# A change to a kernel

A Trainium2 kernel in Tile. Each change is traced through the code before it is run; then its result is given, and at the end why.

## The inputs

From the reference program:

~~~python
kernel_name = 'mk_xattn_ffn_d2_seqx_r4_4a0068'
~~~

The reference program's inputs, by name, type and shape:

~~~text
x: float32 [16, 256, 256]
ctx_1024: float32 [16, 256, 256]
mask_Bx1xSxS2_ik1: int32 [16, 1, 256, 256]
L0_xattn_W_out: float32 [256, 256]
L0_xattn_b_out: float32 [256]
L0_ffn_w1: float32 [1024, 256]
L0_ffn_b1: float32 [1024]
L0_ffn_w2: float32 [256, 1024]
L0_ffn_b2: float32 [256]
L1_xattn_Wq: float32 [256, 256]
L1_xattn_bq: float32 [256]
L1_xattn_Wk: float32 [256, 256]
L1_xattn_bk: float32 [256]
L1_xattn_Wv: float32 [256, 256]
L1_xattn_bv: float32 [256]
L1_xattn_Wo: float32 [256, 256]
L1_xattn_bo: float32 [256]
L1_ffn_Wfc_s: float32 [256, 1024]
L1_ffn_bfc_s: float32 [1024]
L1_ffn_Wproj_s: float32 [1024, 256]
L1_ffn_bproj_s: float32 [256]
L1_ffn_Wr: float32 [256, 8]
L1_ffn_Wfc: float32 [8, 256, 1024]
L1_ffn_bfc: float32 [8, 1024]
L1_ffn_Wproj: float32 [8, 1024, 256]
L1_ffn_bproj: float32 [8, 256]
~~~

## The kernel

This version passes the check below. Parts that the changes do not touch are left out, as marked.

~~~python
from contextlib import ExitStack
import concourse.bass as bass
import concourse.tile as tile
from concourse import bass_isa, mybir
from concourse._compat import with_exitstack
from concourse.masks import make_identity
F32 = mybir.dt.float32
BF16 = mybir.dt.bfloat16
I32 = mybir.dt.int32
U32 = mybir.dt.uint32
AF = mybir.ActivationFunctionType
ALU = mybir.AluOpType
AX = mybir.AxisListType
PSUM = bass.MemoryType.PSUM
DRAM = bass.MemoryType.DRAM
P = 128
LN_EPS = 1e-5
Q_EPS = 1e-8
MAGIC = 12582912.0
MASKED = -(2.0**62) * 1.359375
@with_exitstack
def tile_kernel(ctx: ExitStack, tc: tile.TileContext, io: dict, out: bass.AP):
    nc = tc.nc
    x_d, ctx_d, mask_d = io["x"], io["ctx_1024"], io["mask_Bx1xSxS2_ik1"]
    B, S, D = x_d.shape
    H, HD = 16, 16
    DC = D // P
    QT = S // P
    NT = B * QT
    F = io["L0_ffn_w1"].shape[0]
    FC = F // P
    NE = io["L1_ffn_Wr"].shape[1]
    TB = 4
    NB = NT // TB
    BPB = TB // QT
    TOPK = 6
    scale = 1.0 / float(D) ** 0.5
    big = ctx.enter_context(tc.tile_pool(name="big", bufs=1))
    const = ctx.enter_context(tc.tile_pool(name="const", bufs=1))
    small = ctx.enter_context(tc.tile_pool(name="small", bufs=4))
    until_moe = ctx.enter_context(ExitStack())
    early = until_moe.enter_context(tc.tile_pool(name="early", bufs=1, side="right"))
    kx = until_moe.enter_context(tc.tile_pool(name="kx", bufs=3, side="right"))
    dram = ctx.enter_context(tc.tile_pool(name="dram", bufs=1, space=DRAM))
    x = big.tile([P, NT, D], F32, tag="x", name="x")
    warm = const.tile([P, 1], F32, name="warm")
    def load_x(b0, b1):
        for b in range(b0, min(b1, B)):
            nc.sync.dma_start(
                x[:, b * QT : (b + 1) * QT, :], x_d[b].rearrange("(t p) d -> p t d", p=P)
            )
    load_x(0, 1)
    ident = const.tile([P, P], F32, name="ident")
    make_identity(nc, ident)
    ones16 = const.tile([P, P], BF16, name="ones16")
    nc.vector.memset(ones16, 1.0)
    ident16 = const.tile([P, P], BF16, name="ident16")
    nc.scalar.copy(ident16, ident)
    ones = const.tile([P, P], F32, name="ones")
    nc.vector.memset(ones, 1.0)
    ST = 256
    HT = ST // 2
    NPAIR = 2 * NT * P
    NF = -(-(NPAIR - NE * (ST - 1)) // ST)
    NH = (NPAIR + NE * (HT - 1)) // HT - 2 * NF
    MT = NF + NH
    tile_at = [2 * j if j < NF else NF + j for j in range(MT)]
    NCLR = -(-(2 * NF + NH) // 2)
    woutT = early.tile([P, DC, D], F32, name="woutT")
    w1T = early.tile([P, DC, F], BF16, name="w1T")
    w2T = early.tile([P, FC, D], BF16, name="w2T")
    sw1 = early.tile([P, FC], F32, name="sw1")
    def ln_stats(mv, t):
        st = small.tile([P, 6], F32, tag="bn", name=f"bn_{t}")
        nc.vector.bn_stats(st, x[:, t, :])
        nc.vector.bn_aggr(mv[:, t, :], st)
    def ln_rstd(rstd, mv, t0, n, who, by=1.0):
        ve = small.tile([P, n], F32, tag="ve", name=f"ve_{who}_{t0}")
        nc.vector.tensor_scalar(ve, mv[:, t0 : t0 + n, 1], LN_EPS, None, ALU.add)
        first = small.tile([P, n], I32, tag="r0", name=f"r0_{who}_{t0}")
        nc.vector.tensor_scalar(first, ve.bitcast(I32), -0.5, float(0x5F3759DF), ALU.mult, ALU.add)
        y = first.bitcast(F32)
        for i in range(3):
            last = i == 2
            k = by if last else 1.0
            u = small.tile([P, n], F32, tag="r1", name=f"r1_{who}_{t0}_{i}")
            nc.vector.tensor_mul(u, y, y)
            nc.vector.scalar_tensor_tensor(u, u, -0.5 * k, ve, ALU.mult, ALU.mult)
            z = rstd[:, t0 : t0 + n] if last else y
            nc.vector.scalar_tensor_tensor(z, u, 1.5 * k, y, ALU.add, ALU.mult)
    def ln_apply(dst, mv, rstd, t):
        nc.vector.tensor_scalar(
            dst, x[:, t, :], mv[:, t, 0:1], rstd[:, t : t + 1], ALU.subtract, ALU.mult
        )
    def new_stats(who):
        mv = const.tile([P, NT, 2], F32, tag="mv_" + who, name="mv_" + who)
        rstd = const.tile([P, NT], F32, tag="rstd_" + who, name="rstd_" + who)
        return mv, rstd
    mv0, rstd0 = new_stats("0")
    mv1, rstd1 = new_stats("1")
    mv2, rstd2 = new_stats("2")
    mv3, rstd3 = new_stats("3")
    rmax1 = early.tile([P, NT], F32, name="rmax1")
    wkq = early.tile([P, DC, D], F32, name="wkq")
    wvo = early.tile([P, DC, D], F32, name="wvo")
    bkq = early.tile([P, DC], F32, name="bkq")
    kbq = early.tile([P, DC], F32, name="kbq")
    bvo3 = early.tile([P, D], BF16, name="bvo3")
    csum = early.tile([P, DC, B], F32, name="csum")
    with tc.tile_pool(name="pa", bufs=2) as pa, tc.tile_pool(
        name="ps_w", bufs=3, space=PSUM
    ) as ps_w, tc.tile_pool(name="ps_o", bufs=1, space=PSUM) as ps_o, tc.tile_pool(
        name="ps_m", bufs=1, space=PSUM
    ) as ps_m, tc.manual_schedule(engines={mybir.EngineType.PE}):
        def mtile(shape, name, dtype=F32):
            return ps_m.tile(shape, dtype, tag="m", name=name)
        def columns():
            bt = mtile([P, n_rows], "bt")
            nc.tensor.transpose(bt, brows, ident[:n_rows, :n_rows])
            nc.scalar.copy(bcol, bt)
            yield
        def prep_wout():
            wraw = pa.tile([P, DC, D], F32, tag="wout", bufs=1, name="wout_raw")
            nc.gpsimd.dma_start(wraw, io["L0_xattn_W_out"].rearrange("(c p) d -> p c d", p=P))
            yield
            for ec in range(DC):
                tp = mtile([P, DC, P], f"wo_t{ec}")
                for dc in range(DC):
                    nc.tensor.transpose(tp[:, dc, :], wraw[:, ec, dc * P : (dc + 1) * P], ident)
                nc.scalar.copy(woutT[:, :, ec * P : (ec + 1) * P], tp)
                yield
        integers = {}
        def quant_weight(w_d, s, who):
            n_out, n_in = w_d.shape
            oc_n = n_out // P
            step = max(512 // n_in, 1)
            w = pa.tile([P, oc_n, n_in], F32, tag="wraw", bufs=1, name="w_" + who)
            nc.gpsimd.dma_start(w, w_d.rearrange("(c p) d -> p c d", p=P))
            yield
            for c in range(0, oc_n, step):
                nc.vector.tensor_reduce(
                    s[:, c : c + step],
                    w[:, c : c + step, :],
                    axis=AX.X,
                    op=ALU.max,
                    apply_absolute_value=True,
                )
                yield
            nc.vector.tensor_scalar(s, s, Q_EPS, 1.0 / 127.0, ALU.max, ALU.mult)
            r = small.tile([P, oc_n], F32, tag="wr" + who, bufs=1, name="r_" + who)
            nc.vector.reciprocal(r, s)
            for c in range(0, oc_n, step):
                for i in range(c, c + step):
                    nc.vector.tensor_scalar(
                        w[:, i, :], w[:, i, :], r[:, i : i + 1], MAGIC, ALU.mult, ALU.add
# ... lines 156 to 159 left out
                yield
            while who == "w2" and "w1_turned" not in integers:
                yield
            q = pa.tile([P, oc_n, n_in], BF16, tag="wq", bufs=1, name="q_" + who)
# ... lines 164 to 171 left out
        def turn_weight(wT, who):
            while who not in integers:
                yield
            q = integers[who]
# ... lines 176 to 188 left out
        sw2 = early.tile([P, DC], F32, name="sw2")
        def turned(w, wT, who):
            for ec in range(DC):
                tp = mtile([P, DC, P], f"{who}_t{ec}")
                for c in range(DC):
                    nc.tensor.transpose(tp[:, c, :], w[:, c, ec * P : (ec + 1) * P], ident)
                nc.scalar.copy(wT[:, ec, :], tp.rearrange("p c q -> p (c q)"))
                yield
        def product(dst, aT, b_):
# ... lines 198 to 208 left out
            yield
        def by_vector(dst, aT, at):
            pw = mtile([P, DC], dst.name + "_p")
            for c in range(DC):
                for ec in range(DC):
                    nc.tensor.matmul(
                        pw[:, c : c + 1],
                        aT[:, ec, c * P : (c + 1) * P],
                        bcol[:, at + ec : at + ec + 1],
                        start=(ec == 0),
                        stop=(ec == DC - 1),
# ... lines 220 to 222 left out
        def pair_weights():
            wT = [
                pa.tile([P, DC, D], F32, tag="turned", bufs=2, name=f"turned{i}") for i in range(2)
# ... lines 226 to 231 left out
            wvT = pa.tile([P, DC, D], F32, tag="turned", bufs=2, name="turned2")
            bvb = pa.tile([P, DC, P], F32, tag="dg", bufs=1, name="bvb")
# ... lines 234 to 243 left out
            left = pa.tile([P, D], F32, tag="bvo", bufs=1, name="bvo")
            nc.vector.tensor_tensor(left, pw, bo_row, ALU.add)
            nc.vector.memset(bvo3, 0.0)
            for i in range(3):
                part = pa.tile([P, D], BF16, tag="bvo_part", bufs=1, name=f"bvo_part{i}")
# ... lines 249 to 253 left out
        def background():
            yield from prep_wout()
            yield from columns()
            yield from pair_weights()
            yield from turn_weight(w1T, "w1")
            yield from turn_weight(w2T, "w2")
        def integer_weights():
            yield from quant_weight(io["L0_ffn_w1"], sw1, "w1")
            yield from quant_weight(io["L0_ffn_w2"], sw2, "w2")
        def stats0(b0, b1):
            t0, t1 = b0 * QT, b1 * QT
            for t in range(t0, t1):
                ln_stats(mv0, t)
            ln_rstd(rstd0, mv0, t0, t1 - t0, "0", scale)
        def stats_ahead():
            yield
            yield
            for b0, b1 in [(3, 4)] + [(b, b + 2) for b in range(4, B, 2)]:
                for b in range(b0, b1):
                    for t in range(b * QT, (b + 1) * QT):
                        ln_stats(mv0, t)
                    yield
                ln_rstd(rstd0, mv0, b0 * QT, (b1 - b0) * QT, "0", scale)
                yield
                for _ in range(0 if b0 == 3 else 5):
                    yield
        G = H // 4
        HP = 32
        cxps = [pa.tile([P, QT, H, HP], F32, tag=f"cxp{i}", bufs=1, name=f"cxp{i}") for i in range(4)]
        qps = [pa.tile([P, QT, H, HP], F32, tag=f"qp{i}", bufs=1, name=f"qp{i}") for i in range(2)]
        def clear_context(t_, eng):
            eng.memset(t_, 0.0)
            for g in range(G):
                eng.memset(t_[:, :, 4 * g : 4 * g + 4, HD + g : HD + g + 1], 1.0)
            eng.memset(t_[:, :, :, HD + G : HD + G + 1], 1.0)
# ... lines 289 to 291 left out
        mxcs = [pa.tile([P, QT, 4, HP], F32, tag=f"mxc{i}", bufs=1, name=f"mxc{i}") for i in range(2)]
# ... lines 293 to 305 left out
        def clear_slots(j0, j1, after):
            with tc.issue_after(after):
                for j in range(j0, min(j1, NCLR)):
                    nc.gpsimd.dma_start(
                        xs_d[j * ST : (j + 1) * ST, :].rearrange("(t p) d -> p t d", p=P), zero
                    )
        seqs, fetched = {}, {}
        order = {}
        def behind():
            return tc.issue_after(order["last"])
        def fetch(b):
            cx = pa.tile([P, QT, D], F32, tag="cx", bufs=2, name=f"cx{b}")
            nc.sync.dma_start(cx, ctx_d[b].rearrange("(t p) d -> p t d", p=P))
            mi = pa.tile([P, QT, S], I32, tag="mi", name=f"mi{b}")
            nc.sync.dma_start(mi, mask_d[b, 0].rearrange("(t p) k -> p t k", p=P))
            fetched[b] = cx, mi
        def prep(b):
            if b not in fetched:
                fetch(b)
            cx, mi = fetched.pop(b)
# ... lines 326 to 335 left out
            mb = pa.tile([P, QT, S], BF16, tag="mb", bufs=3, name=f"mb{b}")
# ... lines 337 to 346 left out
            if b == 0:
                order["last"] = last.ins
            with behind():
                nc.vector.tensor_scalar(mb, mi, 0.0, MASKED, ALU.is_equal, ALU.mult)
            if b > 1 and b + 2 < B:
                fetch(b + 2)
            kT = pa.tile([P, G, S], F32, tag="kT", bufs=3, name=f"kT{b}")
            qT = pa.tile([P, G, S], F32, tag="qT", bufs=3, name=f"qT{b}")
            mbT = pa.tile([P, QT, S], BF16, tag="mbT", bufs=3, name=f"mbT{b}")
            mx = small.tile([P, QT, H], F32, tag="mx", name=f"mx{b}")
# ... lines 357 to 379 left out
        def largest(b, r):
            pr = seqs[b]
            qt, gp = divmod(r, 2)
            sps = [ps_w.tile([P, 2, 2, S], F32, tag="w", name=f"sp{b}_{r}_{j}") for j in range(2)]
# ... lines 384 to 393 left out
            for j in range(4):
                for g in range(2):
                    h = 4 * (2 * gp + g) + j
                    junk = pa.tile([P, S], BF16, tag="junk", name=f"junk{b}_{r}_{h}")
                    order["last"] = nc.vector.tensor_tensor_reduce(
                        out=junk,
                        in0=sps[j // 2][:, j % 2, g, :],
# ... lines 401 to 407 left out
        def shift(b):
            pr = seqs[b]
            mxc = mxcs[b % 2]
            if b < 2:
                nc.gpsimd.memset(mxc, 0.0)
            with tc.high_priority():
                nc.vector.tensor_scalar(
                    mxc[:, :, :, HD : HD + G],
# ... lines 416 to 421 left out
            for t in range(QT):
                nc.tensor.transpose(
                    tp[:, t, :], mxc[:, t].rearrange("p j c -> p (j c)"), ident
                )
            with tc.high_priority():
                for gs in (slice(0, 1), slice(1, G)) if b == 0 else (slice(0, G),):
                    to = pr["qT"][:, gs, :]
# ... lines 429 to 434 left out
            if b == 0:
                order["last"] = done
            yield
        def weights(b, g, pTs):
            pr = seqs[b]
            tps = [ps_w.tile([P, 2, QT, S], F32, tag="w", name=f"st{b}_{g}_{i}") for i in range(2)]
# ... lines 441 to 461 left out
            for i in range(2):
                pT = pa.tile([P, 2, QT, S], F32, tag="pT", bufs=4, name=f"pT{b}_{g}_{i}")
# ... lines 464 to 466 left out
        def values(b, g, pTs):
            pr = seqs[b]
            if g == 0:
                pr["oT"] = pa.tile([P, G, S], F32, tag="oT", name=f"oT{b}")
            if g % 2 == 0:
                pr["o"] = ps_o.tile([P, 2, S], F32, tag="o", name=f"o{b}_{g}")
# ... lines 473 to 484 left out
        def finish(b):
            pr = seqs.pop(b)
            o = pa.tile([P, QT, H, HD], F32, tag="o", name=f"on{b}")
            for t in range(QT):
# ... lines 489 to 495 left out
                ri = small.tile([P, H], F32, tag="ri", name=f"ri{b}_{t}")
                with tc.high_priority():
                    nc.vector.reciprocal(ri, tp[:, :, HD + G])
                    nc.vector.tensor_tensor(
# ... lines 500 to 513 left out
            onT = pa.tile([P, DC, QT, P], F32, tag="onT", name=f"onT{b}")
# ... lines 515 to 523 left out
            for t in range(QT):
                nc.gpsimd.tensor_tensor(xb[:, t, :], xb[:, t, :], bout_row, ALU.add)
            with tc.high_priority():
                nc.vector.tensor_tensor(xb, pp, xb, ALU.add)
            yield
        def summary(b):
            for t in range(QT):
                ln_stats(mv1, b * QT + t)
                yield
            nc.vector.tensor_reduce(
                rmax1[:, b * QT : (b + 1) * QT],
                x[:, b * QT : (b + 1) * QT, :],
                axis=AX.X,
                op=ALU.max,
            )
            yield
        def piece(gen):
            if gen is not None:
                next(gen, None)
        nc.scalar.activation(warm, ones[:, 0:1], AF.Exp)
# ... lines 544 to 550 left out
        piece(first_prep)
        with behind():
            stats0(1, 2)
        first_prep = prep(1)
# ... lines 555 to 572 left out
        brows = early.tile([n_rows, P], F32, name="brows")
        at, cols = 0, []
        for v_d, n in vecs:
            nc.sync.dma_start(brows[at : at + n, :], v_d.rearrange("(r q) -> r q", q=P))
            cols.append(at)
            at += n
        bcol = const.tile([P, n_rows], F32, name="bcol")
        C_B1, C_B2, C_BQ, C_BK, C_BV, C_BFS = cols
        def row_bcast(name):
            t = early.tile([P, D], F32, name="row_" + name)
            nc.sync.dma_start(t, io[name].partition_broadcast(P))
            return t
        bout_row = row_bcast("L0_xattn_b_out")
        bo_row = row_bcast("L1_xattn_bo")
        def load_w(name, eng):
            t = early.tile([P, DC, D], F32, name="w_" + name)
            eng.dma_start(t, io[name].rearrange("(c p) e -> p c e", p=P))
            return t
# ... lines 591 to 594 left out
        wr = early.tile([P, DC, NE], F32, name="wr")
        nc.gpsimd.dma_start(wr, io["L1_ffn_Wr"].rearrange("(c p) e -> p c e", p=P))
        bps_row = const.tile([P, D], F32, name="bps_row")
        nc.gpsimd.dma_start(bps_row, io["L1_ffn_bproj_s"].partition_broadcast(P))
        zsel = early.tile([P, 2 * B - 1], F32, name="zsel")
        nc.vector.memset(zsel, 0.0)
        nc.vector.memset(zsel[:, B - 1 : B], 1.0 / D)
        avg = early.tile([B, B], F32, name="avg")
        nc.vector.memset(avg, 1.0 / B)
        iota_l = early.tile([B, S], F32, name="iota_l")
# ... lines 605 to 607 left out
        iota_j = const.tile([P, MT], F32, name="iota_j")
        nc.gpsimd.iota(
            iota_j[:, :NF],
            pattern=[[2, NF]],
            base=0,
            channel_multiplier=0,
            allow_small_or_imprecise_dtypes=True,
        )
        nc.gpsimd.iota(
            iota_j[:, NF:],
            pattern=[[1, NH]],
            base=2 * NF,
            channel_multiplier=0,
            allow_small_or_imprecise_dtypes=True,
        )
        before = const.tile([P, P], F32, name="before")
# ... lines 624 to 627 left out
        XW = D + 2
        xs_d = dram.tile([NCLR * ST, XW], F32, name="xs_d")
        ys_d = dram.tile([2 * (NT * P + ST), D], F32, name="ys_d")
        iota_e = const.tile([P, NE], F32, name="iota_e")
# ... lines 632 to 634 left out
        iota_p = const.tile([NE, 1], F32, name="iota_p")
# ... lines 636 to 638 left out
        bfc8 = const.tile([NE, F], F32, name="bfc8")
        nc.gpsimd.dma_start(bfc8, io["L1_ffn_bfc"])
        zero = early.tile([P, ST // P, XW], F32, name="zero")
# ... lines 642 to 654 left out
        for _ in shift(0):
            pass
        with behind():
            stats0(2, 3)
        load_x(5, 9)
        pend = None
        for b in range(B + 1):
            nxt = prep(b + 2) if b + 2 < B else rest
# ... lines 663 to 669 left out
            for r in range(4):
# ... lines 671 to 676 left out
                piece(jobs[r][0])
                if pend is not None:
                    values(*pend)
                piece(jobs[r][1])
                pend = (b, r, []) if b < B else None
                wts = weights(*pend) if b < B else None
                piece(wts)
                piece(jobs[r][2])
# ... lines 685 to 687 left out
                for m in later:
                    largest(*divmod(m, 4))
                with behind():
                    piece(ahead)
                    if r < 3:
# ... lines 693 to 701 left out
    def all_max(dst, src, who):
        nc.gpsimd.partition_all_reduce(dst, src, P, bass_isa.ReduceOp.max)
    sc = ctx.enter_context(tc.tile_pool(name="sc", bufs=1))
    gp = until_moe.enter_context(tc.tile_pool(name="gp", bufs=1, side="right"))
    cTs = [
        (kx if b < 4 else gp).tile([P, QT * XW], F32, tag=f"cT{b}", bufs=1, name=f"cT{b}")[:, : DC * S].rearrange(
# ... lines 708 to 712 left out
    gq = until_keys.enter_context(tc.tile_pool(name="gq", bufs=1, side="right"))
    gT = gq.tile([P, B, DC, S], F32, name="gT")
    with tc.tile_pool(name="pb", bufs=2) as pb, tc.tile_pool(
        name="ps_h", bufs=2, space=PSUM
    ) as ps_h, tc.tile_pool(name="ps_b", bufs=2, space=PSUM) as ps_b, tc.tile_pool(
        name="ps_y", bufs=2, space=PSUM
    ) as ps_y:
        ln_rstd(rstd1, mv1, 0, NT, "1")
        g0 = sc.tile([P, NT], F32, name="g0")
        nc.vector.tensor_tensor(g0, rmax1, mv1[:, :, 0], ALU.subtract)
        nc.vector.tensor_mul(g0, g0, rstd1)
        g1 = sc.tile([P, 1], F32, name="g1")
        nc.vector.tensor_reduce(g1, g0, axis=AX.X, op=ALU.max)
        s_in = sc.tile([P, 1], F32, name="s_in")
        all_max(s_in, g1, "in")
        nc.vector.tensor_scalar(s_in, s_in, Q_EPS, 1.0 / 255.0, ALU.max, ALU.mult)
        r_in = sc.tile([P, 1], F32, name="r_in")
        nc.vector.reciprocal(r_in, s_in)
        s1 = sc.tile([P, FC], F32, name="s1")
        nc.vector.tensor_scalar(s1, sw1, s_in, None, ALU.mult)
        bq1 = sc.tile([P, FC], F32, name="bq1")
# ... lines 734 to 737 left out
        rq = sc.tile([P, NT], F32, name="rq")
        nc.vector.tensor_scalar(rq, rstd1, r_in, None, ALU.mult)
        qT = pb.tile([P, DC, NT * P], BF16, tag="qT", bufs=1, name="qT")
        hmax = sc.tile([P, FC, NB], F32, name="hmax")
        def first(blk, ph, fc):
            for c in range(DC):
                nc.tensor.matmul(
                    ph,
                    w1T[:, c, fc * P : (fc + 1) * P],
                    qT[:, c, blk * 512 : (blk + 1) * 512],
                    start=(c == 0),
                    stop=(c == DC - 1),
                )
        def keys1(b):
            cx = kx.tile([P, QT, D], F32, tag="cx", name=f"ck{b}")
            nc.sync.dma_start(cx, ctx_d[b].rearrange("(t p) d -> p t d", p=P))
            tp = ps_b.tile([P, DC, QT, P], F32, tag="b", name=f"ctp{b}")
# ... lines 755 to 765 left out
            pk = ps_b.tile([P, DC, S], F32, tag="b", name=f"pk{b}")
# ... lines 767 to 779 left out
        def values1(b, pool, tag):
            pv = pool.tile([P, QT, D], F32, tag=tag, name=f"pv{b}")
# ... lines 782 to 798 left out
        for blk in range(NB):
            qi = pb.tile([P, TB, D], BF16, tag="qi", name=f"qi{blk}")
            for i in range(TB):
                t = blk * TB + i
                u = pb.tile([P, D], F32, tag="u", bufs=4, name=f"u{t}")
# ... lines 804 to 806 left out
            for c in range(DC):
                tp = ps_b.tile([P, TB, P], BF16, tag="b", name=f"qtp{blk}_{c}")
# ... lines 809 to 813 left out
            for f0 in range(0, FC, 2):
                ph = ps_h.tile([P, 2, 512], F32, tag="h", name=f"ph1_{blk}_{f0}")
# ... lines 816 to 824 left out
        m1 = sc.tile([P, FC], F32, name="m1")
# ... lines 826 to 828 left out
        m2 = sc.tile([P, 1], F32, name="m2")
        nc.vector.tensor_reduce(m2, m1, axis=AX.X, op=ALU.max)
        s_h = sc.tile([P, 1], F32, name="s_h")
        all_max(s_h, m2, "h")
        nc.vector.tensor_scalar(s_h, s_h, Q_EPS, 1.0 / 255.0, ALU.max, ALU.mult)
        r_h = sc.tile([P, 1], F32, name="r_h")
        nc.vector.reciprocal(r_h, s_h)
        a1 = sc.tile([P, FC], F32, name="a1")
        nc.vector.tensor_scalar(a1, s1, r_h, None, ALU.mult)
        c1 = sc.tile([P, FC], F32, name="c1")
        nc.vector.tensor_scalar(c1, bq1, r_h, None, ALU.mult)
        s2 = sc.tile([P, DC], F32, name="s2")
        nc.vector.tensor_scalar(s2, sw2, s_h, None, ALU.mult)
        bq2 = sc.tile([P, DC], F32, name="bq2")
# ... lines 843 to 846 left out
        def hidden(blk, hq, f0):
            ph = ps_h.tile([P, 2, 512], F32, tag="h", name=f"ph2_{blk}_{f0}")
            for f in range(2):
                fc = f0 + f
                first(blk, ph[:, f, :], fc)
                h32 = pb.tile([P, 512], F32, tag="h32", bufs=4, name=f"h32_{blk}_{fc}")
# ... lines 853 to 860 left out
        def second(blk, hq):
            yT = pb.tile([P, DC, 512], F32, tag="yT", name=f"yT{blk}")
            for c in range(DC):
                py = ps_y.tile([P, 512], F32, tag="y", name=f"py{blk}_{c}")
# ... lines 865 to 876 left out
            for i0 in range(0, TB, 2):
                t = blk * TB + i0
                tp = ps_b.tile([P, 2, D], F32, tag="b", name=f"ytp{blk}_{i0}")
# ... lines 880 to 891 left out
                yield
        pend = None
        for blk in range(NB + 1):
            hq = pb.tile([P, FC, 512], BF16, tag="hq", name=f"hq{blk}") if blk < NB else None
            for f0 in range(0, FC, 2):
                if blk < NB:
                    hidden(blk, hq, f0)
                if pend is not None:
                    next(pend, None)
            pend = second(blk, hq) if blk < NB else None
    sw = ctx.enter_context(tc.tile_pool(name="sw", bufs=1))
    def load_expert(e):
        fc_d = io["L1_ffn_Wfc_s"] if e < 0 else io["L1_ffn_Wfc"][e]
        pj_d = io["L1_ffn_Wproj_s"] if e < 0 else io["L1_ffn_Wproj"][e]
        wf = sw.tile([P, DC, F], F32, tag="wf", name=f"wf{e}")
        nc.sync.dma_start(wf, fc_d.rearrange("(c p) f -> p c f", p=P))
        wp = sw.tile([P, FC, D], F32, tag="wp", name=f"wp{e}")
        nc.sync.dma_start(wp, pj_d.rearrange("(c p) d -> p c d", p=P))
        return wf, wp
    shared_w = load_expert(-1)
    W = S + P
    md = dram.tile([B, P, W], F32, name="md")
    banks = ctx.enter_context(ExitStack())
    ps_c = banks.enter_context(tc.tile_pool(name="ps_c", bufs=3, space=PSUM))
    ps_d = banks.enter_context(tc.tile_pool(name="ps_d", bufs=2, space=PSUM))
    ps_r = banks.enter_context(tc.tile_pool(name="ps_r", bufs=1, space=PSUM))
    pr = ps_r.tile([B, S], F32, tag="r", name="pr")
    with tc.tile_pool(name="pc", bufs=2) as pc:
        def diagonals(b, skew):
            nc.tensor.matmul(
                pr, zsel[:, B - 1 - b : 2 * B - 1 - b], skew, start=(b == 0), stop=(b == B - 1)
            )
# ... lines 924 to 926 left out
        for blk in range(NB):
            xn = pc.tile([P, TB, D], F32, tag="xn", name=f"xn2_{blk}")
            for i in range(TB):
                ln_apply(xn[:, i, :], mv2, rstd2, blk * TB + i)
            q = pc.tile([P, DC, BPB, W], F32, tag="q", name=f"q{blk}")
            for c in range(DC):
                tp = ps_c.tile([P, BPB, QT, P], F32, tag="c", name=f"x2tp{blk}_{c}")
# ... lines 934 to 941 left out
            for i in range(BPB):
                b = blk * BPB + i
                pm = ps_d.tile([P, S], F32, tag="d", name=f"pm{b}")
# ... lines 945 to 955 left out
                m = pc.tile([P, W], F32, tag="m", bufs=3, name=f"m{b}")
# ... lines 957 to 959 left out
                skew = pc.tile([P, S], F32, tag="skew", bufs=5, name=f"skew{b}")
# ... lines 961 to 972 left out
    with tc.tile_pool(name="pt", bufs=1) as pc:
        r = pc.tile([B, S], F32, tag="r", bufs=1, name="r")
        pk = ps_d.tile([B, 1], F32, tag="d", name="pconst")
        bkb = pc.tile([P, DC, B], F32, name="bkb")
        for c in range(DC):
            nc.vector.tensor_scalar(
                bkb[:, c, :],
                bcol[:, C_BK + c : C_BK + c + 1].to_broadcast([P, B]),
                float(S),
                None,
                ALU.mult,
# ... lines 984 to 996 left out
        kconst = pc.tile([B, 1], F32, name="kconst")
        nc.vector.tensor_scalar(kconst, pk, 1.0 / D, None, ALU.mult)
        nc.vector.tensor_scalar(r, pr, kconst, None, ALU.add)
        pm = ps_r.tile([B, S], F32, tag="r", name="pmean")
# ... lines 1001 to 1004 left out
        mean = pc.tile([B, S], F32, tag="mean", bufs=1, name="mean")
        nc.vector.tensor_copy(mean, pm)
        top = pc.tile([B, 8], F32, tag="top", bufs=1, name="top")
        nc.vector.max(top, mean)
        idx = pc.tile([B, 8], U32, tag="idx", bufs=1, name="idx")
        nc.vector.max_index(idx, top, mean)
        idf = pc.tile([B, 8], F32, tag="idf", bufs=1, name="idf")
        nc.vector.tensor_copy(idf, idx)
        sel = pc.tile([B, S], F32, tag="sel", bufs=1, name="sel")
# ... lines 1014 to 1018 left out
        off = pc.tile([B, S], F32, tag="off", bufs=1, name="off")
        nc.vector.tensor_scalar(off, sel, -1.0, 3.0e38, ALU.add, ALU.mult)
        z = pc.tile([B, S], F32, tag="z", bufs=1, name="z")
        nc.vector.tensor_tensor(z, r, off, ALU.add)
        zm = pc.tile([B, 1], F32, tag="zm", bufs=1, name="zm")
# ... lines 1024 to 1026 left out
        zs = pc.tile([B, 1], F32, tag="zs", bufs=1, name="zs")
        nc.vector.tensor_reduce(zs, z, axis=AX.X, op=ALU.add)
        nc.vector.reciprocal(zs, zs)
        cw = pc.tile([B, 2, S], F32, tag="cw", bufs=1, name="cw")
        for i in range(2):
            nc.vector.tensor_scalar(cw[:, i, ::-1], z, zs, None, ALU.mult)
        cd = dram.tile([B, 2 * S], F32, name="cd")
        nc.sync.dma_start(cd, cw.rearrange("b i s -> b (i s)"))
    late = ctx.enter_context(tc.tile_pool(name="late", bufs=1))
    with tc.tile_pool(name="pe", bufs=2) as pc:
        xnT = late.tile([P, DC, NT * P], F32, name="xnT")
        xn3 = []
        plg = ps_r.tile([P, NT, NE], F32, tag="lg", name="plg")
        def delays(b):
            cm = pc.tile([P, QT, S], F32, tag="cm", bufs=3, name=f"cm{b}")
# ... lines 1042 to 1045 left out
            po = ps_d.tile([P, QT, D], F32, tag="d", name=f"po{b}")
# ... lines 1047 to 1059 left out
        def norm3(blk):
            ln_rstd(rstd3, mv3, blk * TB, TB, "3")
            xn = []
            for b in range(blk * BPB, (blk + 1) * BPB):
                rows = (kx if b < 4 else gp).tile(
# ... lines 1065 to 1077 left out
            for c in range(DC):
                tp = ps_c.tile([P, TB, P], F32, tag="c", name=f"x3tp{blk}_{c}")
# ... lines 1080 to 1097 left out
            if blk > 0:
                norm3(blk - 1)
        norm3(NB - 1)
        lg = sc.tile([P, NT, NE], F32, name="lg")
        nc.vector.tensor_copy(lg, plg)
    banks.close()
    ps_f = ctx.enter_context(tc.tile_pool(name="ps_f", bufs=4, space=PSUM))
    ps_p = ctx.enter_context(tc.tile_pool(name="ps_p", bufs=2, space=PSUM))
    ps_g = ctx.enter_context(tc.tile_pool(name="ps_g", bufs=2, space=PSUM))
    md_ = ctx.enter_context(tc.tile_pool(name="md_", bufs=1))
    l8 = md_.tile([P, NT, 8], F32, name="l8")
    i8 = md_.tile([P, NT, 8], U32, name="i8")
    for t in range(NT):
        nc.vector.max(l8[:, t, :], lg[:, t, :])
        nc.vector.max_index(i8[:, t, :], l8[:, t, :], lg[:, t, :])
    if8 = md_.tile([P, NT, 2], F32, name="if8")
    nc.vector.tensor_copy(if8, i8[:, :, 0:2])
    iob = iota_e.unsqueeze(1).to_broadcast([P, NT, NE])
    hot = [md_.tile([P, NT, NE], F32, name=f"hot{k}") for k in range(2)]
    for k in range(2):
        nc.vector.tensor_tensor(
            hot[k], iob, if8[:, :, k : k + 1].to_broadcast([P, NT, NE]), ALU.is_equal
        )
    both = md_.tile([P, NT, NE], F32, name="both")
    nc.vector.tensor_tensor(both, hot[0], hot[1], ALU.add)
    cur, step = both, 1
    while step < NT:
        nxt = md_.tile([P, NT, NE], F32, tag="scan", bufs=2, name=f"scan{step}")
        nc.vector.tensor_copy(nxt[:, :step, :], cur[:, :step, :])
        nc.vector.tensor_tensor(nxt[:, step:, :], cur[:, step:, :], cur[:, : NT - step, :], ALU.add)
        cur, step = nxt, 2 * step
    rank = md_.tile([P, NT, NE], F32, name="rank")
    nc.vector.tensor_tensor(rank, cur, both, ALU.subtract)
    pq = ps_g.tile([P, 2, NE], F32, tag="g", name="pcount")
    nc.tensor.matmul(pq[:, 0, :], before, cur[:, NT - 1, :], start=True, stop=True)
    nc.tensor.matmul(pq[:, 1, :], ones, cur[:, NT - 1, :], start=True, stop=True)
    cnt = md_.tile([P, 2, NE], F32, name="cnt")
    nc.vector.tensor_copy(cnt, pq)
    nn = md_.tile([P, 2, NE], F32, name="nn")
    nc.vector.tensor_scalar(
        nn[:, 0, :], cnt[:, 1, :], 1.0 / ST, -(ST - 1) / 2 / ST, ALU.mult, ALU.add
    )
    nc.vector.tensor_scalar(
        nn[:, 1, :], cnt[:, 1, :], 1.0 / HT, (HT - 1) / 2 / HT, ALU.mult, ALU.add
    )
    nc.vector.tensor_scalar(nn, nn, MAGIC, MAGIC, ALU.add, ALU.subtract)
    nc.vector.tensor_scalar(nn[:, 0, :], nn[:, 0, :], 2.0, None, ALU.mult)
    nc.vector.tensor_tensor(nn[:, 1, :], nn[:, 1, :], nn[:, 0, :], ALU.subtract)
    at = md_.tile([P, 2, NE + 1], F32, name="at")
    nc.vector.memset(at[:, :, 0:1], 0.0)
    for e in range(1, NE + 1):
        nc.vector.tensor_tensor(at[:, :, e], at[:, :, e - 1], nn[:, :, e - 1], ALU.add)
    nc.vector.tensor_scalar(at[:, 1, :], at[:, 1, :], at[:, 0, NE : NE + 1], None, ALU.add)
    nc.vector.tensor_tensor(
        rank, rank, cnt[:, 0, :].unsqueeze(1).to_broadcast([P, NT, NE]), ALU.add
    )
    full = md_.tile([P, NE], F32, name="full")
    nc.vector.tensor_scalar(full, nn[:, 0, :], float(HT), None, ALU.mult)
    move = md_.tile([P, NE], F32, name="move")
    nc.vector.tensor_tensor(move, at[:, 1, :NE], at[:, 0, :NE], ALU.subtract)
    nc.vector.scalar_tensor_tensor(move, move, float(HT), full, ALU.mult, ALU.subtract)
    past = md_.tile([P, NT, NE], F32, name="past")
    nc.vector.tensor_tensor(past, rank, full.unsqueeze(1).to_broadcast([P, NT, NE]), ALU.is_ge)
    nc.vector.tensor_tensor(past, past, move.unsqueeze(1).to_broadcast([P, NT, NE]), ALU.mult)
    nc.vector.tensor_tensor(rank, rank, past, ALU.add)
    nc.vector.tensor_scalar(full, at[:, 0, :NE], float(HT), None, ALU.mult)
    nc.vector.tensor_tensor(rank, rank, full.unsqueeze(1).to_broadcast([P, NT, NE]), ALU.add)
    slot = md_.tile([P, 2, NT], F32, name="slot")
    pick = md_.tile([P, NT, NE], F32, name="pick")
    for k in range(2):
        nc.vector.tensor_tensor(pick, rank, hot[k], ALU.mult)
        nc.vector.tensor_reduce(slot[:, k, :], pick, axis=AX.X, op=ALU.add)
    slot_i = md_.tile([P, 2, NT], U32, name="slot_i")
    nc.vector.tensor_copy(slot_i, slot)
    ej = md_.tile([P, MT], F32, name="ej")
    ge = md_.tile([P, MT, NE], F32, name="ge")
    n2 = md_.tile([P, 2, MT], F32, name="n2")
    for i in range(2):
        nc.vector.tensor_tensor(
            ge,
            iota_j.unsqueeze(2).to_broadcast([P, MT, NE]),
            at[:, i, :NE].unsqueeze(1).to_broadcast([P, MT, NE]),
            ALU.is_ge,
        )
        nc.vector.tensor_reduce(n2[:, i, :], ge, axis=AX.X, op=ALU.add)
    nc.vector.tensor_scalar(ej, n2[:, 1, :], 0.0, float(-NE), ALU.is_gt, ALU.mult)
    nc.vector.tensor_tensor(ej, ej, n2[:, 0, :], ALU.add)
    nc.vector.scalar_tensor_tensor(ej, n2[:, 1, :], -1.0, ej, ALU.add, ALU.add)
    ei = md_.tile([1, MT], I32, name="ei")
    nc.vector.tensor_copy(ei, ej[0:1, :])
    ed = md_.tile([P, NT], F32, name="ed")
    nc.vector.tensor_tensor(ed, l8[:, :, 1], l8[:, :, 0], ALU.subtract)
    nc.scalar.activation(ed, ed, AF.Exp)
    gw = md_.tile([P, NT, 2], F32, name="gw")
    nc.vector.tensor_scalar(gw[:, :, 1], ed, 1.0, None, ALU.add)
    nc.vector.reciprocal(gw[:, :, 0], gw[:, :, 1])
    nc.vector.tensor_tensor(gw[:, :, 1], gw[:, :, 0], ed, ALU.mult)
    scatters = []
    def scatter(t, after):
        if t % QT == 0:
            nc.vector.tensor_copy(xn3[t // QT][:, :, 1 + D], if8[:, t : t + QT, 0])
        for k in range(2):
            ins = nc.gpsimd.indirect_dma_start(
                out=xs_d,
                out_offset=bass.IndirectOffsetOnAxis(ap=slot_i[:, k, t : t + 1], axis=0),
                in_=xn3[t // QT][:, t % QT, :],
                in_offset=None,
            ).ins
            for other in scatters:
                tc.declare_no_dep(ins, other, reason="distinct slots")
            tc.add_manual_dep(
                ins,
                after.name,
                mybir.DependencyInfo(mybir.DependencyClass.Sync, mybir.DependencyReason.DATA),
                reason="a batch with each unit",
            )
            scatters.append(ins)
    oneT = md_.tile([NE, MT], F32, name="oneT")
    nc.vector.tensor_scalar(oneT, ej[:NE, :], iota_p, None, ALU.is_equal)
    pq = ps_g.tile([P, FC, MT], F32, tag="g", name="pbias")
    for fc in range(FC):
        nc.tensor.matmul(
            pq[:, fc, :], bfc8[:, fc * P : (fc + 1) * P], oneT, start=True, stop=True
        )
    bsel = md_.tile([P, MT, FC], F32, name="bsel")
    nc.vector.tensor_copy(bsel.rearrange("p j f -> p f j"), pq)
    with tc.tile_pool(name="pd", bufs=2) as pd:
        first_acts = []
        def hidden_part(wf, rhs, bias, name, n=ST):
            hT = pd.tile([P, FC, ST], F32, tag="hT", bufs=3, name="hT" + name)
            acts = []
            for fc in range(FC):
                ph = ps_f.tile([P, ST], F32, tag="f", name=f"pf{name}_{fc}")[:, :n]
                for c in range(DC):
                    nc.tensor.matmul(
                        ph,
                        wf[:, c, fc * P : (fc + 1) * P],
                        rhs[:, c, :],
                        start=(c == 0),
                        stop=(c == DC - 1),
                    )
                acts.append(
                    nc.scalar.activation(
                        hT[:, fc, :n], ph, AF.Gelu_apprx_tanh, bias=bias[:, fc : fc + 1]
                    ).ins
                )
            if name[0] == "s":
                first_acts.append(acts[0])
            return hT
        NU = NT * P // ST
        U0 = 11
        def shared_fc(u):
            return hidden_part(
                shared_w[0],
                xnT[:, :, u * ST : (u + 1) * ST],
                bcol[:, C_BFS : C_BFS + FC],
                f"s{u}",
            )
        def shared_proj(u, hT):
            wp = shared_w[1]
            t0 = 2 * u
            po = ps_p.tile([P, 2, D], F32, tag="p", name=f"pps{u}")
            for i in range(2):
                for fc in range(FC):
                    nc.tensor.matmul(
                        po[:, i, :],
                        hT[:, fc, i * P : (i + 1) * P],
                        wp[:, fc, :],
                        start=(fc == 0),
                        stop=(fc == FC - 1),
                    )
            xu = x[:, t0 : t0 + 2, :]
            nc.vector.tensor_tensor(xu, po, xu, ALU.add)
            nc.vector.tensor_tensor(
                xu, xu, bps_row.unsqueeze(1).to_broadcast([P, 2, D]), ALU.add
            )
        def routed_fc(j):
            n = ST if j < NF else HT
            nt = n // P
            e = nc.sync.value_load(ei[0:1, j : j + 1], min_val=0, max_val=NE - 1)
            wf = mw.tile([P, DC, F], F32, tag="wf", name=f"wf{j}")
            nc.sync.dma_start(
                wf,
                io["L1_ffn_Wfc"][bass.ds(e, 1)].rearrange("o (c p) f -> p (o c) f", p=P),
            )
            wp = mw.tile([P, FC, D], F32, tag="wp", name=f"wp{j}")
            nc.sync.dma_start(
                wp,
                io["L1_ffn_Wproj"][bass.ds(e, 1)].rearrange("o (c p) d -> p (o c) d", p=P),
            )
            bj = pe.tile([P, D], F32, tag="bj", bufs=4, name=f"bj{j}")
            nc.sync.dma_start(bj, io["L1_ffn_bproj"][bass.ds(e, 1), :].to_broadcast([P, D]))
            xj = pe.tile([P, 2, XW], F32, tag="xj", bufs=4, name=f"xj{j}")
            ins = nc.sync.dma_start(
                xj[:, :nt, :],
                xs_d[tile_at[j] * HT : tile_at[j] * HT + n, :].rearrange("(t p) d -> p t d", p=P)
            ).ins
            for other in scatters:
                tc.add_manual_dep(
                    ins,
                    other.name,
                    mybir.DependencyInfo(mybir.DependencyClass.Sync, mybir.DependencyReason.DATA),
                    reason="any scatter may fill this tile",
                )
            tp = ps_g.tile([P, DC, 2, P], F32, tag="g", name=f"xjtp{j}")
            for c in range(DC):
                for t in range(nt):
                    nc.tensor.transpose(tp[:, c, t, :], xj[:, t, 1 + c * P : 1 + (c + 1) * P], ident)
            xjT = pe.tile([P, DC, ST], F32, tag="xjT", name=f"xjT{j}")
            nc.vector.tensor_copy(
                xjT[:, :, :n], tp[:, :, :nt, :].rearrange("p c t q -> p c (t q)")
            )
            return wp, bj, xj, hidden_part(wf, xjT[:, :, :n], bsel[:, j, :], f"r{j}", n)
        def routed_proj(j, wp, bj, xj, hT):
            nt = (ST if j < NF else HT) // P
            po = ps_p.tile([P, 2, D], F32, tag="p", name=f"ppr{j}")
            for i in range(nt):
                for fc in range(FC):
                    nc.tensor.matmul(
                        po[:, i, :],
                        hT[:, fc, i * P : (i + 1) * P],
                        wp[:, fc, :],
                        start=(fc == 0),
                        stop=(fc == FC - 1),
                    )
            yj = pe.tile([P, 2, D], F32, tag="yj", bufs=4, name=f"yj{j}")
            done = nc.vector.tensor_tensor(
                yj[:, :nt, :],
                po[:, :nt, :],
                bj.unsqueeze(1).to_broadcast([P, nt, D]),
                ALU.add,
            ).ins
            to = pe.tile([P, 2], U32, tag="to", bufs=6, name=f"to{j}")
            with tc.issue_after(done):
                nc.vector.scalar_tensor_tensor(
                    to[:, :nt],
                    xj[:, :nt, 1 + D],
                    ej[:, j : j + 1],
                    xj[:, :nt, 0],
                    ALU.not_equal,
                    ALU.add,
                )
            for i in range(nt):
                nc.gpsimd.indirect_dma_start(
                    out=ys_d,
                    out_offset=bass.IndirectOffsetOnAxis(ap=to[:, i : i + 1], axis=0),
                    in_=yj[:, i, :],
                    in_offset=None,
                )
        pend = None
        for u in range(U0):
            hT = shared_fc(u)
            if 1 <= u <= NT // 4:
                for t in range(4 * (u - 1), 4 * u):
                    scatter(t, first_acts[u])
            if pend is not None:
                shared_proj(*pend)
            pend = (u, hT)
        shared_proj(*pend)
        until_moe.close()
        mw = ctx.enter_context(tc.tile_pool(name="mw", bufs=3, side="right"))
        pe = ctx.enter_context(tc.tile_pool(name="pe_", bufs=2, side="right"))
        order = []
        for i in range(max(NF, NH)):
            order += [i] * (i < NF) + [NF + i] * (i < NH)
        pend = None
        for j in order:
            wp, bj, xj, hT = routed_fc(j)
            if pend is not None:
                routed_proj(*pend)
            pend = (j, wp, bj, xj, hT)
        routed_proj(*pend)
        def combine(u):
            t0 = 2 * u
            yg = mw.tile([P, 8 * D], F32, tag=("wf", "wp")[u % 2], name=f"yg{u}")[
                :, : 4 * D
            ].rearrange("p (t d) -> p t d", t=2)
            nc.sync.dma_start(
                yg,
                ys_d[2 * t0 * P : 2 * (t0 + 2) * P, :].rearrange(
                    "(t p k) d -> p t (k d)", p=P, k=2
                ),
            )
            for t in range(2):
                for k in range(2):
                    nc.vector.scalar_tensor_tensor(
                        x[:, t0 + t, :],
                        yg[:, t, k * D : (k + 1) * D],
                        gw[:, t0 + t, k : k + 1],
                        x[:, t0 + t, :],
                        ALU.mult,
                        ALU.add,
                    )
        def leave(u):
            b, q0 = divmod(2 * u, QT)
            nc.sync.dma_start(
                out[b].rearrange("(t p) d -> p t d", p=P)[:, q0 : q0 + 2, :],
                x[:, 2 * u : 2 * u + 2, :],
            )
        pend, done = None, 0
        for n, u in enumerate(range(U0, NU)):
            hT = shared_fc(u)
            if pend is not None:
                shared_proj(*pend)
            pend = (u, hT)
            upto = min(n * NU // (NU - U0), u)
            for v in range(done, upto):
                combine(v)
                leave(v)
            done = max(done, upto)
        shared_proj(*pend)
        for v in range(done, NU):
            combine(v)
            leave(v)
_INS = [
    "x", "ctx_1024", "mask_Bx1xSxS2_ik1",
    "L0_xattn_W_out", "L0_xattn_b_out",
    "L0_ffn_w1", "L0_ffn_b1", "L0_ffn_w2", "L0_ffn_b2",
    "L1_xattn_Wq", "L1_xattn_bq", "L1_xattn_Wk", "L1_xattn_bk",
    "L1_xattn_Wv", "L1_xattn_bv", "L1_xattn_Wo", "L1_xattn_bo",
    "L1_ffn_Wfc_s", "L1_ffn_bfc_s", "L1_ffn_Wproj_s", "L1_ffn_bproj_s", "L1_ffn_Wr",
    "L1_ffn_Wfc", "L1_ffn_bfc", "L1_ffn_Wproj", "L1_ffn_bproj",
]
_OUTS = [((16, 256, 256), "float32")]
def kernel(**inputs):
    import numpy as _np
    import concourse.bacc as _bacc
    import concourse.tile as _tile
    from concourse import mybir as _mybir
    from concourse.bass_utils import run_bass_kernel_spmd as _run
    nc = _bacc.Bacc("TRN2", target_bir_lowering=False, num_devices=1)
    arrays, io = {}, {}
    for name in _INS:
        a = _np.ascontiguousarray(inputs[name])
        arrays[f"in_{name}_dram"] = a
        io[name] = nc.dram_tensor(
            f"in_{name}_dram", a.shape, _mybir.dt.from_np(a.dtype), kind="ExternalInput"
        ).ap()
    outs = []
    for i, (shape, dtype) in enumerate(_OUTS):
        dt = _mybir.dt.from_np(_np.dtype(dtype))
        outs.append(nc.dram_tensor(f"out_{i}_dram", shape, dt, kind="ExternalOutput").ap())
    with _tile.TileContext(nc) as tc:
        tile_kernel(tc, io, outs[0])
    r = _run(nc, [arrays], core_ids=[0])
    got = tuple(r.results[0][f"out_{i}_dram"] for i in range(len(_OUTS)))
    return got[0]
~~~

## The check

Each version is built for the chip and then run in the instruction-level simulator with its race detector on. The run must end, and the outputs must be finite and agree with the reference within bounds. A version can fail by a data race, a semaphore race, a deadlock, NaN or inf, wrong values, a read of memory that it has not written, or a refusal by the build. The simulator fills memory that was never written with NaN and refuses most reads of bytes that still belong to an earlier tile. Tile gives a tile its slot at its first write; tiles of one tag take their slots in the order in which the code first writes them, while other ready work may be reordered; a deadlock over slots is found when the kernel is built.

## Change 1, to the kernel above

~~~diff
--- before.py
+++ after.py
@@ -64,6 +64,7 @@
     NF = -(-(NPAIR - NE * (ST - 1)) // ST)
     NH = (NPAIR + NE * (HT - 1)) // HT - 2 * NF
     MT = NF + NH
+    NL = 3
     tile_at = [2 * j if j < NF else NF + j for j in range(MT)]
     NCLR = -(-(2 * NF + NH) // 2)
     woutT = early.tile([P, DC, D], F32, name="woutT")
@@ -1183,6 +1184,8 @@
     nc.vector.tensor_scalar(ej, n2[:, 1, :], 0.0, float(-NE), ALU.is_gt, ALU.mult)
     nc.vector.tensor_tensor(ej, ej, n2[:, 0, :], ALU.add)
     nc.vector.scalar_tensor_tensor(ej, n2[:, 1, :], -1.0, ej, ALU.add, ALU.add)
+    nt_i = md_.tile([1, 1], I32, name="nt_i")
+    nc.vector.tensor_scalar(nt_i, at[0:1, 1, NE : NE + 1], -float(NF), None, ALU.add)
     ei = md_.tile([1, MT], I32, name="ei")
     nc.vector.tensor_copy(ei, ej[0:1, :])
     ed = md_.tile([P, NT], F32, name="ed")
@@ -1360,13 +1363,19 @@
         order = []
         for i in range(max(NF, NH)):
             order += [i] * (i < NF) + [NF + i] * (i < NH)
-        pend = None
-        for j in order:
-            wp, bj, xj, hT = routed_fc(j)
-            if pend is not None:
-                routed_proj(*pend)
-            pend = (j, wp, bj, xj, hT)
-        routed_proj(*pend)
+        n_tiles = nc.values_load(nt_i[0:1, 0:1], min_val=1, max_val=MT)
+        def routed(js):
+            pend = None
+            for j in js:
+                wp, bj, xj, hT = routed_fc(j)
+                if pend is not None:
+                    routed_proj(*pend)
+                pend = (j, wp, bj, xj, hT)
+            routed_proj(*pend)
+        order = [j for j in order if j < MT - NL] + list(range(MT - NL, MT))
+        routed(order[:-NL])
+        with tc.If(n_tiles > MT - NL):
+            routed(order[-NL:])
         def combine(u):
             t0 = 2 * u
             yg = mw.tile([P, 8 * D], F32, tag=("wf", "wp")[u % 2], name=f"yg{u}")[
~~~

### Trace

1. The diff, hunk by hunk.
   - Hunk 1 adds the Python constant `NL = 3`, with no memory.
   - Hunk 2 adds tile `nt_i` ([1, 1] I32, pool `md_`, bufs 1, its own tag) and one VectorE `tensor_scalar` from `at[0:1, 1, NE : NE + 1]` minus `NF`.
   - Hunk 3 adds `nc.values_load(nt_i...)` and wraps the unit loop in `routed(js)`. It moves tiles MT-3 to MT-1 to the end of `order` and puts them under `tc.If(n_tiles > MT - NL)`. The tags inside are `wf`, `wp`, `bj`, `xj`, `xjT`, `hT`, `yj`, `to`, and PSUM tags `g`, `f`, `p`. The DRAM tiles are `xs_d` (read) and `ys_d` (written).

2. Constants. The output shape gives B=16, S=256, so NT=32 and NPAIR=2·32·128=8192. NE is 8: it comes from a weight shape, `L1_ffn_Wr`, which is [256, 8]. With NE=8, NF = ceil((8192-8·255)/256) = ceil(6152/256) = 25. NH = (8192+1016)//128 - 50 = 71-50 = 21. MT = 46 and MT-NL = 43.

3. Does `at[0, 1, NE]` count tiles, as its new use needs? `nn[:, 0, :]` is rounded from cnt/256 - 255/512, the floor, and then multiplied by 2, so it holds twice the full tiles of each expert. `nn[:, 1, :]` is the ceiling of cnt/128 minus that. The loop `for e in range(1, NE + 1)` makes prefix sums, so at[0][NE] = 2f. After `nc.vector.tensor_scalar(at[:, 1, :], at[:, 1, :], at[:, 0, NE : NE + 1], None, ALU.add)`, at[1][NE] = 2f + h, the end of the used area in units of HT. This is not a count of tiles by itself, so the subtraction must be checked.

4. What does subtracting NF give? `tile_at` is 2j for j<25 and 25+j otherwise. Tile 25 sits at 50, tile 43 at 68 and tile 45 at 70. A half tile j is used exactly when NF + j < 2f + h, that is j < 2f + h - NF. The value in `nt_i` is therefore the number of used tiles. If f is above 25, the extra full tiles lie at 50 and up and are handled as pairs of half tiles; the same inequality covers them. f is never below NF because each floor loses at most 255 rows per expert, which is how NF is formed.

5. Is a used tile ever skipped? The branch is skipped when n_tiles <= 43. Used tiles are then j = 0..42, all in the unconditional list. At n_tiles = 44 the branch runs and does tiles 43, 44 and 45, of which 44 and 45 are empty, as in the earlier version. At the maximum, 2f+h <= 71 gives n_tiles <= 46 = MT. At the minimum 2f+h >= 64 gives 39. The bounds `min_val=1, max_val=MT` hold. The two ends and the threshold agree, so no off-by-one appears.

6. The new list. The original `order` alternates 0,25,1,26,...,17,42,18,43,19,44,20,45,21,...,24. The filter `j < MT - NL` drops 43, 44, 45, and they are appended. `order[:-NL]` is 43 entries ending in 24; `order[-NL:]` is [43, 44, 45]. Each tile occurs once.

7. Could skipping leave bytes of `ys_d` that `combine` reads? `combine` reads rows 0 to 2·NT·P-1 = 8191. A real row's destination comes from `xj[:nt, ..., 0]` plus the expert comparison, taken by the used tile that holds its slot. `rank` and `move` place each pair in a slot below 2f+h times HT, so every real row is written by a tile with j < n_tiles. Empty tiles only carry cleared rows; the fill of `zero` is left out, but not writing its rows cannot remove a real pair's write. No unwritten row is read because of the skip.

8. Operand legality of the new VectorE instruction. It has one SBUF fp32 input, an immediate -25.0 and an int32 SBUF output, on one partition starting at 0. The Trainium skill's VectorE page states fp32 compute with integers exact below 2^24; the values are at most 71. The code writes converted integers the same way in `nc.vector.tensor_copy(ei, ej[0:1, :])`. The memset and adds on `at` write the source before it, on all 128 partitions. `nt_i` is written once before `values_load`, and Tile sees that dependence through the tile. The added space is one padded tiny tile, 32 bytes a partition.

9. Is the condition known on every engine that must branch? The inner code uses PE, ACT, DVE, GpSimd and SP. The value is loaded by `nc.values_load`, on `nc` rather than on one engine as `nc.sync.value_load` is, and gets a name used in `tc.If`. No line restricts the load to SP. The plain comparison is the documented form of `If`, with the operator turned round.

10. Do any tiles straddle the block's edge with a wait that cannot be met? `routed(order[:-NL])` ends in `routed_proj(*pend)`, so unit 24 is finished in program order before the branch. `pend` is local. Inside, the trips are: fc(43), fc(44), proj(43), fc(45), proj(44), proj(45). `wf` and `wp` have 3 slots for 3 tiles, `hT` 3, `xj`, `bj` and `yj` 4 each, `xjT` 2, where a reuse waits only for the matmuls of the unit two before. PSUM `g` has 2 and `p` 2, with readers inside the block. `ps_f` rotates 4 and each is released by its activation. Slots taken in the block wait only for work before it or in it; no cycle appears.

11. After the block, `combine` takes `yg` under tags `wf` and `wp`, whose previous owners may be in the block. On the skipped path those owners have done no work, so the semaphores must agree for both paths. All semaphores here are Tile's, and `If` is its construct, scheduled as one unit. No manual increment or clear is inside.

12. Manual edges in the block. `add_manual_dep(ins, other.name, ...)` makes the `xj` load wait on the scatters, all issued in the shared units before. `tc.issue_after(done)` names an instruction of the same block. Neither edge makes an instruction outside wait for one inside, so no reverse edge or skipped producer arises.

13. DMA order to `ys_d`. The Trainium skill's DMA page says that two DMAs on one queue are not ordered and that the completion semaphore is needed. The `combine` loads name the same DRAM tile `ys_d` that the conditional scatters write, so Tile tracks the write before the read, across the branch as well. Duplicated dump rows are never read.

14. Weighing. The count, threshold, list split, coverage of output rows and slots all close. The riskiest new access is the read of `ys_d` in `combine` after a possibly skipped block. It is closed by `tile_at` together with `nt_i` = 2f+h-NF, which places every real pair in an executed tile, and by Tile's dependence on `ys_d`. The remaining doubt is how the builder treats the load and the branch. The forecast is a pass.

Verdict before the run: it passes the check (chance of passing: 77 in 100).

### Result

The version passed the check.

## Why change 1 passed

A near version produced NaN or inf:

~~~text
NonfiniteError: ys_d_415 has 13824 nan elements, 10.546875%
~~~

From that version to this one:

~~~diff
--- before.py
+++ after.py
@@ -1373,4 +1373,5 @@
                 pend = (j, wp, bj, xj, hT)
             routed_proj(*pend)
+        order = [j for j in order if j < MT - NL] + list(range(MT - NL, MT))
         routed(order[:-NL])
         with tc.If(n_tiles > MT - NL):
~~~

With NE=8, NF=25, NH=21, MT=46. `nt_i` holds the used tiles: full tiles 0..24 are always used, and half tiles fill upwards, so only the highest indices can be empty. The guarded block must therefore hold 43, 44, 45. The alternating list ends 20, 45, 21, 22, 23, 24, because NF exceeds NH.

The near version lacks `order = [j for j in order if j < MT - NL] + list(range(MT - NL, MT))`, so its `order[-NL:]` was 22, 23, 24: full tiles with real rows, guarded by a test about tiles 43 to 45. Its run must have skipped the block. Those rows of `ys_d` stayed unwritten and `combine` read them. The message fits one `combine` load: 512 rows of 256 are 131072 elements, and 13824 are 54 rows, 10.546875%. Three skipped full tiles hold up to 768 of 8192 rows, about 9.4% on average, so the share is likely one load's part.

The added line puts the highest indices last, so what is skipped at `n_tiles` of 43 or less holds no real pair. The rule comes from the code: skipping a block must leave nothing unwritten that is read later. The message confirms it.

On a chip. No chip run of this version is shown, and a pass in the simulator leaves that open.

The trace in hindsight. The forecast was right. Steps 5, 6 and 7 decided it: the threshold, the reordered tail 43, 44, 45, and the fact that no real row depends on a skipped tile. Step 6 wrote out the original tail, "20,45,21,...,24", which is just where the near version broke, though it did not say what would happen without the filter. Step 2's NE=8 follows from the printed shape of `L1_ffn_Wr`. Step 7's "Empty tiles only carry cleared rows" and step 13's "Duplicated dump rows are never read" lean on the left-out fill of `zero`. The result settles the doubt of steps 9 and 14 about the load and the branch building and running in the simulator.

To carry over. When a tail of a work list is put under a runtime count, write out the list's real last entries and check that they are the ones the count calls empty, since skipped units leave their output rows unwritten.
